# A change to a kernel

A Trainium2 kernel in Tile. Each change is traced through the code before it is run; then its result is given, and at the end why.

## The inputs

The reference program's inputs, by name, type and shape:

~~~text
x: float32 [12500, 64]
src: int32 [212500]
dst: int32 [212500]
edge_attr_8: float32 [212500, 8]
edge_type_16: int32 [212500]
L0_gnn_weight: float32 [16, 64, 64]
L1_gnn_W1: float32 [136, 64]
L1_gnn_b1: float32 [64]
L1_gnn_W2: float32 [64, 64]
L1_gnn_b2: float32 [64]
~~~

## The kernel

This version passes the check below. Parts that the changes do not touch are left out, as marked.

~~~python
from contextlib import ExitStack, contextmanager
import numpy as np
import concourse.bacc as bacc
import concourse.bass as bass
import concourse.tile as tile
from concourse import mybir
from concourse._compat import with_exitstack
from concourse.bass_utils import run_bass_kernel_spmd
from concourse.masks import make_identity, make_upper_triangular
F32 = mybir.dt.float32
BF16 = mybir.dt.bfloat16
I32 = mybir.dt.int32
# ... lines 13 to 16 left out
PSUM = bass.MemoryType.PSUM
DRAM = bass.MemoryType.DRAM
P = 128
N = 12500
D = 64
R = 16
EA = 8
# ... lines 24 to 35 left out
DA = D + 1
G = 4
W = 40
WT = 12
RW = R * WT
RH = R // 2
HW = RH * WT
AHEAD = 128
BS = 2
AHEAD2 = BS * P
NTC = -(-(E - N) // P)
NGC = -(-NTC // G)
ROW = 208
WIN = 224
CL = 202
PARTS = EP // (P * ROW)
RAWG = 8
RAWT = RAWG * G
RAWE = RAWT * P
CUT = 28
SHIFT = RAWG - CUT // G
NG1 = NGC + SHIFT
UPTO = [0, 188, 384, 580, 776, 972, 1168, 1364, 2 * -(-NTC // 2)]
PMAX = max(b - a for a, b in zip(UPTO, UPTO[1:]))
EC = EP - N + P * 8 // 5 + 7
LROW = 416
LWIN = 672
LN = 32
LPARTS = EP // (P * LROW)
KWIN = 432
KCL = 400
SUB = 16
IN_SUB = 3
LOOPS_UPTO = [0, 2560, 5632, 8704, NB * P]
SRC = 1 << 14
MOVE = 1 << 19
L1_PE, L1_ADD = (2, 1), (5, 2)
L2_Z, L2_HID, L2_PE, L2_ADD = (3, 1), (4, 1), (6, 1), (9, 1)
BEGIN = 8
def turns(lag, n, early=lambda g: 0, before=0):
    most, least = lag
    of = {}
    for g in range(n):
        of.setdefault(max(early(g), g - before + max(least, min(most, most - (g - (n - 40)) // 4))), []).append(g)
    return of
NW = NB * P + W
SLACK = 2
SN = BS * P
NFIN = NB // BS + 1
BLOCKS = [(BS * k, BS) for k in range(NFIN - 2)] + [(NB - 2, 1), (NB - 1, 1)]
NREG = NFIN - 3
FIN = [8 * (k + 1) + SLACK - 1 for k in range(NREG)] + [384, 388, NGC - 1]
STEP = [sum(f < g for f in FIN) for g in range(NGC)]
FIN1 = [8 * (k + 1) + SLACK - 1 + SHIFT for k in range(NREG)] + [384 + SHIFT, 388 + SHIFT, NG1 - 1]
STEP1 = [sum(f < g for f in FIN1) for g in range(NG1)]
def bounds():
    least, most = [(0, 0)], [(0, 0)]
    for k in range(NFIN - 1):
        b0, nb = BLOCKS[k]
        end = (b0 + nb) * P
        x = (FIN1[k] + 1 - SHIFT) * G * P
        least.append((x + end, end))
        ahead = end + AHEAD - WT
# ... lines 99 to 109 left out
WE = W + EA
# ... lines 111 to 116 left out
SB = 8
# ... lines 118 to 122 left out
REC = 4 + EA
def bc(ap, axis, n, shape):
    return ap.unsqueeze(axis).to_broadcast(shape)
# ... lines 126 to 128 left out
):
    nc = tc.nc
    V, S, G_, T = nc.vector, nc.scalar, nc.gpsimd, nc.tensor
# ... lines 132 to 138 left out
    attr_c = dram.tile([EC * EA, 1], F32, name="attr_c")
    attr_l = dram.tile([NB * P * EA, 1], F32, name="attr_l")
    turned_c = dram.tile([NGC * G * EA, P], F32, name="turned_c")
    turned_l = dram.tile([NB * EA, P], F32, name="turned_l")
# ... lines 143 to 173 left out
    def layer_norm(pool, x3, b0, nb, name):
# ... lines 175 to 177 left out
        V.tensor_tensor(h, x3[:, b0 : b0 + nb, :], bc(mv[:, :, 0], 2, D, shape), op=ALU.subtract)
        V.scalar_tensor_tensor(h, h, 0.0, bc(rs, 2, D, shape), op0=ALU.max, op1=ALU.mult)
# ... lines 180 to 193 left out
    def front(pool, xf):
        for k, nb in enumerate(FRONT):
# ... lines 196 to 199 left out
            last = V.scalar_tensor_tensor(off, mv[:, :, 0], -1.0, rs, op0=ALU.mult, op1=ALU.mult)
# ... lines 201 to 203 left out
            if on_s < nb:
                v = slice(on_s, nb)
                shape = [P, nb - on_s, D]
                V.tensor_tensor(x_b[:, v, :], x_b[:, v, :], bc(mv[:, v, 0], 2, D, shape), op=ALU.subtract)
                V.scalar_tensor_tensor(x_b[:, v, :], x_b[:, v, :], 0.0, bc(rs[:, v], 2, D, shape), op0=ALU.max, op1=ALU.mult)
            nc.sync.dma_start(h_rows.rearrange("(p j) c -> p j c", p=P)[:, j0 : j0 + nb, :], x_b)
            yield last
    def in_order():
        with ExitStack() as c2:
# ... lines 213 to 215 left out
            prep = c3.enter_context(tc.tile_pool(name="prep", bufs=2))
# ... lines 217 to 285 left out
            w1c = own.tile([EA, D], F32, name="w1c")
            hid_l = [own.tile([P, BS, DA], F32, name=f"hid_l{k}") for k in range(2)]
# ... lines 288 to 299 left out
            def weights():
# ... lines 301 to 306 left out
                Q_.dma_start(attr_l[N * EA :, :].rearrange("(n c) o -> n (c o)", c=EA), zero[: NB * P - N, :EA])
# ... lines 308 to 336 left out
            def places_of(c, psA):
# ... lines 338 to 354 left out
                if c == 0:
                    e = prep.tile([EARLY * 2, 2, P], I32, name="p_e", bufs=1)
                    V_.tensor_single_scalar(e, q[: EARLY * 2, :, :, 0], SRC - 1, op=ALU.bitwise_and)
                    Q_.dma_start(src_e[:, :], e.rearrange("r i e -> r (i e)"))
                yield from take(bank)
                turned = psA.tile([P, 2, PMAX // 2], F32, name="hT", bufs=1)
                for i in range(2):
                    T_.transpose(turned[:, i, :n], d[:n, i, :], ident[:n, :n])
                yield from rest(2)
                S_.copy(local[:, b0 : b0 + nt].rearrange("p (r i) -> p i r", i=2), turned[:, :, :n])
                bank.clear()
                yield
            def rows_of(t, q, h, w, n):
                return bass.AP(tensor=t.tensor, offset=t.offset + (q * P + h) * LROW * w, ap=[[2 * LROW * w, P // 2], [1, n * w]])
            def load_halves(to, t, q, w, n, at=0):
                for h in range(2):
                    of = rows_of(t, q, h, w, n)
                    if at:
                        of = bass.AP(tensor=of.tensor, offset=of.offset + at * w, ap=[list(a) for a in of.ap])
                    Q_.dma_start(to[h * P // 2 : (h + 1) * P // 2], of)
            def first_halves(q):
                f = prep.tile([P // 2, 2], I32, name="r_first")
                Q_.dma_start(f, bass.AP(tensor=dst.tensor, offset=dst.offset + q * P * LROW, ap=[[2 * LROW, P // 2], [LROW, 2]]))
# ... lines 378 to 384 stand in the diff
                load_halves(d, dst, q, 1, KWIN + 1)
                load_halves(a, attr, q, EA, KWIN)
                d0 = prep.tile([P, 1], F32, name="k_d0")
                few = prep.tile([P, 1], F32, name="k_few")
# ... lines 389 to 397 stand in the diff
                yield
                V_.tensor_tensor(m, past[:, 1:], past[:, :KWIN], op=ALU.is_equal)
                yield
                V_.tensor_tensor(v, m, past[:, :KWIN], op=ALU.mult)
                yield
                V_.tensor_single_scalar(next(odds_of), past[:, KWIN - 1 : KWIN], float(KWIN - 1 - KCL), op=ALU.is_gt)
                V_.tensor_single_scalar(few, past[:, LROW : LROW + 1], float(LROW - KCL), op=ALU.is_lt)
                V_.scalar_tensor_tensor(next(odds_of), d[:, LROW : LROW + 1], float(N), few, op0=ALU.is_lt, op1=ALU.mult)
                V_.scalar_tensor_tensor(at, place_c[:, q, :], 2.0, firsts, op0=ALU.mult, op1=ALU.subtract)
                V_.tensor_scalar(at, at, 0.0, float(EC - KCL), op0=ALU.max, op1=ALU.min)
                V_.tensor_single_scalar(to, at, float(EA), op=ALU.mult)
                yield
# ... lines 410 to 415 stand in the diff
                        V_.copy_predicated(
                            a3[:, e0:e1], wide(move[:, e0 + n : e1 + n], [P, e1 - e0, EA]), a3[:, e0 + n : e1 + n]
                        )
                        yield
                    if k < 4:
                        V_.copy_predicated(v[:, : KWIN - n], move[:, n:], v[:, n:])
                    yield
# ... lines 423 to 429 stand in the diff
                load_halves(d, dst, q, 1, LWIN + 1)
# ... lines 431 to 443 stand in the diff
                yield from rest(12)
                V_.tensor_copy(d0, d[:, :1])
                V_.tensor_scalar(past, d, d0, None, op0=ALU.subtract)
                yield
                V_.tensor_tensor(few, past[:, SUB::SUB], base, op=ALU.subtract)
                V_.scalar_tensor_tensor(gaps, few, float(IN_SUB), few, op0=ALU.is_gt, op1=ALU.mult, accum_out=next(odds_of))
                V_.tensor_single_scalar(to, firsts, float(NB * P - LN), op=ALU.min)
                V_.tensor_scalar(to, to, 0.0, float(EA), op0=ALU.max, op1=ALU.mult)
                yield
                t3 = t.rearrange("p (b e) -> p b e", e=SUB)
                p3 = past[:, :LWIN].rearrange("p (b e) -> p b e", e=SUB)
                V_.tensor_tensor(t3, bc(base, 2, SUB, shape), p3, op=ALU.subtract)
                yield
                V_.tensor_tensor(t3, t3, bc(iota_s[:, :SUB], 1, nsub, shape), op=ALU.add)
                yield
                ends = prep.tile([P, LWIN], F32, name="k_e", bufs=1)
                V_.tensor_tensor(ends, past[:, 1:], past[:, :LWIN], op=ALU.subtract)
                yield
                V_.tensor_tensor(v, t, ends, op=ALU.mult)
                yield
# ... lines 464 to 470 stand in the diff
                    es = slice(h * m * SUB, (h + 1) * m * SUB)
                    a = prep.tile([P, KWIN * EA], F32, name="k_a", bufs=1)
# ... lines 473 to 481 stand in the diff
                        )
                        yield
                        if k < 3:
                            V_.copy_predicated(v3[:, :, : SUB - n], m3[:, :, n:], v3[:, :, n:])
                        yield
                    S_.copy(
                        top[:, h * m * IN_SUB : (h + 1) * m * IN_SUB].rearrange("p (b j) c -> p b j c", j=IN_SUB),
                        a4[:, :, :IN_SUB].bitcast(F32),
                    )
                    yield
                top_i = top.bitcast(I32)
# ... lines 493 to 502 stand in the diff
            def turn(of, t0, n, into, psA):
                t = prep.tile([P, 16, EA], F32, name="u_in", bufs=3)[:, :n]
                words = of[t0 * P * EA : (t0 + n) * P * EA, :]
                Q_.dma_start(t, words.rearrange("(t p c) o -> p t (c o)", p=P, c=EA))
                yield
                yield from take(bank)
                by_c = psA.tile([P, P], F32, name="hT", bufs=1)[: n * EA]
                T_.transpose(by_c, t.rearrange("p t c -> p (t c)"), ident)
                yield
                o = prep.tile([P, P], F32, name="u_out", bufs=2)[: n * EA]
                S_.copy(o, by_c)
                bank.clear()
                Q_.dma_start(into[t0 * EA : (t0 + n) * EA, :], o)
                yield
            def turn_all(of, b0, b1, into, psA):
                parts = [turn(of, t, min(16, b1 - t), into, psA) for t in range(b0, b1, 16)]
                for a in parts[:2]:
                    next(a)
                for a, ahead in zip(parts, parts[2:] + [iter(())] * 2):
                    next(ahead, None)
                    yield from rest(2)
                    yield from a
            def turns_of_attrs(psA):
                while len(found) < LPARTS:
                    yield
                yield from turn_all(attr_l, 0, NB, turned_l, psA)
                for q in range(LPARTS):
# ... lines 530 to 540 stand in the diff
                rows, firsts = rows
                at = prep.tile([P // 2, 2], F32, name="c_at")
                to = prep.tile([P // 2, 2], I32, name="c_to")
                f = prep.tile([P, 3, WIN + 1], F32, name="c_f", bufs=1)
                v = prep.tile([P, WIN], I32, name="c_v", bufs=1)
                move = prep.tile([P, WIN], I32, name="c_move", bufs=1)
                w = prep.tile([P, CL, 2], I32, name="c_out")
                dst_w, src_w, typ_w = rows[:, 0, :], rows[:, 1, :WIN], rows[:, 2, :WIN]
                past, m, word = f[:, 0, :], f[:, 1, :WIN], f[:, 2, :WIN]
                V.tensor_copy(d0, dst_w[:, :1])
                V.tensor_scalar(past, dst_w, d0, None, op0=ALU.subtract)
                yield
                V.tensor_tensor(m, past[:, 1:], past[:, :WIN], op=ALU.is_equal)
                V.tensor_tensor(m, m, past[:, :WIN], op=ALU.mult)
                yield
                V.tensor_scalar(word, typ_w, 1.0, 0.0, op0=ALU.add, op1=ALU.max)
                V.tensor_scalar(word, word, float(R + 1), float(SRC), op0=ALU.min, op1=ALU.mult)
                yield
                V.tensor_tensor(word, word, src_w, op=ALU.add)
                V.scalar_tensor_tensor(v, m, float(MOVE), word, op0=ALU.mult, op1=ALU.add)
                yield
                V.tensor_single_scalar(next(odds_of), past[:, WIN - 1 : WIN], float(WIN - 1 - CL), op=ALU.is_gt)
                V.tensor_single_scalar(few, past[:, ROW : ROW + 1], float(ROW - CL), op=ALU.is_lt)
                V.scalar_tensor_tensor(
# ... lines 565 to 570 left out
                for k in range(5):
                    n = 1 << k
                    V.tensor_single_scalar(move, v, MOVE << k, op=ALU.bitwise_and)
                    V.copy_predicated(v[:, : WIN - n], move[:, n:], v[:, n:])
                    yield
                V.tensor_single_scalar(w[:, :, 0], v[:, :CL], MOVE - 1, op=ALU.bitwise_and)
                V.tensor_single_scalar(move[:, :CL], v[:, :CL], 19, op=ALU.logical_shift_right)
                yield
                V.tensor_scalar(w[:, :, 1], move[:, :CL], d0, None, op0=ALU.add)
# ... lines 580 to 592 left out
            def codes_raw():
# ... lines 594 to 605 left out
                V_.tensor_single_scalar(even, rel, 1, op=ALU.bitwise_and)
# ... lines 607 to 615 left out
                V_.scalar_tensor_tensor(d, even, -float(HW - WT // 2), d, op0=ALU.mult, op1=ALU.add)
                V_.scalar_tensor_tensor(d, d, float(1 + HW - WT), ok, op0=ALU.add, op1=ALU.mult)
# ... lines 618 to 638 left out
            def load_loops(q):
                w = prep.tile([P, 3, LWIN + 1], I32, name="l_in", bufs=1)
                Q_.dma_start(w, rows_l[q])
                return w, first_of(rows_l[q], Q_)
            def loops(q, rows, pauses=(8, 16)):
# ... lines 644 to 647 left out
                f = prep.tile([P, 4, LWIN + 1], F32, name="l_f", bufs=1)
                top = prep.tile([P, LN], F32, name="l_top")
                top_i = prep.tile([P, LN], I32, name="l_top_i")
                dst_w, src_w, typ_w = rows[:, 0, :], rows[:, 1, :LWIN], rows[:, 2, :LWIN]
                past, ends, key, typ = f[:, 0, :], f[:, 1, :LWIN], f[:, 2, :LWIN], f[:, 3, :LWIN]
# ... lines 653 to 655 left out
                V_.tensor_tensor(ends, past[:, 1:], past[:, :LWIN], op=ALU.subtract)
# ... lines 657 to 659 left out
                V_.tensor_scalar(key, past[:, :LWIN], -32.0, 32.0 * 64, op0=ALU.mult, op1=ALU.add)
# ... lines 661 to 676 left out
                V_.tensor_single_scalar(few, past[:, LWIN:], float(LN), op=ALU.is_lt)
                V_.scalar_tensor_tensor(next(odds_of), dst_w[:, LWIN:], float(N), few, op0=ALU.is_lt, op1=ALU.mult)
# ... lines 679 to 686 left out
                V_.tensor_copy(top_i, top)
                V_.tensor_single_scalar(top_i, top_i, 31, op=ALU.bitwise_and)
                V_.tensor_scalar(top, top_i, -1.0, None, op0=ALU.add)
# ... lines 690 to 704 left out
            def codes(c, q, row, psA, V, S, T, rest):
                b0, nt = UPTO[c], UPTO[c + 1] - UPTO[c]
                n = nt // 2
                i_ = prep.tile([PMAX // 2, 3, 2, P], I32, name="t_i", bufs=1)
# ... lines 709 to 717 left out
                low, rel, even = (i_[:n, k] for k in range(3))
                sf, d, ok = (f[:n, k] for k in range(3))
                V.tensor_single_scalar(low, word, SRC - 1, op=ALU.bitwise_and)
# ... lines 721 to 723 left out
                V.tensor_single_scalar(even, rel, 1, op=ALU.bitwise_and)
                yield
                V.tensor_tensor(d, q[:n, :, :, 1], bc(first_d, 2, P, [n, 2, P]), op=ALU.subtract)
# ... lines 727 to 730 left out
                V.scalar_tensor_tensor(d, even, -float(HW - WT // 2), d, op0=ALU.mult, op1=ALU.add)
# ... lines 732 to 737 left out
                V.scalar_tensor_tensor(d, d, float(1 + HW - WT), ok, op0=ALU.add, op1=ALU.mult)
# ... lines 739 to 746 left out
                turned = psA.tile([P, 2, 2, PMAX // 2], F32, name="hT", bufs=1)
# ... lines 748 to 761 left out
            def gather(table, idx, g, last):
                t = land.tile([P, G, D], F32, name="rows")
                tiles = [i for i in range(G) if g * G + i < last]
# ... lines 765 to 773 left out
            def relations(code, k, n):
                off = wk.tile([P, G, RW], BF16, name="off_r")
                oh = wk.tile([P, G, RW], F32, name="oh_r", bufs=L1_PE[0] + 2)
# ... lines 777 to 780 left out
            def windows(row, k, top, engine, n=RG):
                with behind(engine.engine):
                    _, vals = nc.values_load_multi_w_load_instructions(
# ... lines 784 to 787 left out
                        skip_runtime_bounds_check_because="no less than 0, and no more than the last place",
# ... lines 789 to 793 left out
            def finish(k, psA):
                t = tables[k % 2]
                b0, nb = BLOCKS[k]
                long = nb == BS
                x_b = wk.tile([P, BS, D], F32, name="x_b", bufs=2)[:, :nb]
# ... lines 799 to 806 left out
                turned = psA.tile([P, BS * P + BS * D], F32, name="pT", bufs=1)
                by_d = turned[:, : nb * P]
                pT = turned[:, BS * P :].rearrange("p (b d) -> p b d", d=D)
# ... lines 810 to 817 left out
                        )
                    if long:
                        yield from rest(2)
                yield from rest(2)
                both = wk.tile([P, BS * P], F32, name="both", bufs=1)
                S_.copy(both[:, : nb * P], by_d)
                yield from rest(2)
                for b in range(nb):
                    T_.matmul(pT[:, b, :], lhsT=both[:, b * P : (b + 1) * P], rhs=ident_2, start=True, stop=True)
                yield from rest(2)
                V_.tensor_tensor(x_b, x_b, pT[:, :nb, :], op=ALU.add)
                Q_.dma_start(x_mid[rows, :].rearrange("(b p) d -> p b d", p=P), x_b)
                st = wk.tile([P, nb, 6], F32, name="s_st")
                mv = wk.tile([P, nb, 2], F32, name="s_mv")
                rs = wk.tile([P, 2, nb], F32, name="s_rs")
                h = wk.tile([P, nb, D], F32, name="s_h")
                for i in range(nb):
                    V_.bn_stats(st[:, i, :], x_b[:, i, :])
                for i in range(nb):
                    V_.bn_aggr(mv[:, i, :], st[:, i, :])
                yield
                S_.activation(rs[:, 0, :], mv[:, :, 1], AF.Sqrt, bias=eps, scale=1.0)
                V_.tensor_tensor(h, x_b, bc(mv[:, :, 0], 2, D, [P, nb, D]), op=ALU.subtract)
                yield from rest(2)
# ... lines 842 to 848 stand in the diff
                hT = wk.tile([P, P], F32, name="hT")
# ... lines 850 to 858 stand in the diff
                        rhs=w1ab[i * D : (i + 1) * D].rearrange("i k o -> i (k o)"),
                        start=True,
                        stop=True,
                    )
                    pabs.append(pab)
                yield from rest(3)
                a = ab[:, 0, :nb, :] if b0 < NB - 2 else a_last[:, b0 - NB + 2 :][:, :nb]
                for i, pab in enumerate(pabs):
                    S_.copy(a[:, i, :], pab[:, 0, :])
                    V_.tensor_tensor(ab[:, 1, i, :], pab[:, 1, :], b1_bc, op=ALU.add)
                rows = slice(b0 * P, (b0 + nb) * P)
                for t, to in [(a, a_early)] * (b0 < NB - 2) + [(a, a_rows), (ab[:, 1, :nb, :], b_rows)]:
                    Q_.dma_start(to[rows, :].rearrange("(b p) d -> p b d", p=P), t)
                yield
            codes_of = {}
            def begin(k, psA):
                b0 = BLOCKS[k][0] + (1 if k else 0)
                n = min(b0 + 2, NB) - b0
                yield from some(tables[k % 2], AHEAD if k else 0, b0, n, psA)
            def some(t, at, b0, n, psA):
                if n <= 0:
                    return
                assert (b0 + n) * P <= LOOPS_UPTO[len(stored)]
                rows = slice(b0 * P, (b0 + n) * P)
                h = prep.tile([P, BS, D], F32, name="b_h", bufs=3)
                rel = prep.tile([P, BS * P], F32, name="b_rel", bufs=3)
# ... lines 885 to 888 left out
                turned = psA.tile([P, BS * P], F32, name="hT", bufs=1)
# ... lines 890 to 909 left out
                        bank.clear()
                    yield
            def verdict(psA):
                lim = prep.tile([1, 2, 2, max(len(LEAST), len(MOST))], I32, name="v_lim", bufs=1)
                bad_l = prep.tile([1, max(len(LEAST), len(MOST))], F32, name="v_bad_l", bufs=1)
                count = prep.tile([P, 1], F32, name="v_count", bufs=1)
                one = prep.tile([P, 1], F32, name="v_one", bufs=1)
                Q_.dma_start(lim[:, 0, :, : len(LEAST)], least.unsqueeze(0))
                Q_.dma_start(lim[:, 1, :, : len(MOST)], most.unsqueeze(0))
                V_.memset(one, 1.0)
                yield from rest(8)
                while len(closed) < LPARTS:
                    yield
                V_.tensor_scalar(first_row, first_row, 0.0, float(N), op0=ALU.max, op1=ALU.min)
                V_.tensor_tensor(place_row, first_row, place_row, op=ALU.subtract)
                yield
                V_.tensor_scalar(place_row, place_row, 0.0, float(SN + AHEAD2 - W), op0=ALU.max, op1=ALU.min)
                for k, (n, op) in enumerate(((len(LEAST), ALU.is_lt), (len(MOST), ALU.is_gt))):
                    V_.scalar_tensor_tensor(
                        bad_l[:, :n], lim[:, k, 0, :n], 0.0, lim[:, k, 1, :n], op0=ALU.add, op1=op,
                        accum_out=next(odds_of)[:1],
                    )
                assert not list(odds_of)
# ... lines 933 to 939 stand in the diff
                yield
            def chain(*parts):
                for part in parts:
                    yield from part
            def prepare(c, psA):
                rows = load_rows(c, Q_)
                yield from rest(6)
                yield from compact(c, rows, V_, rest)
                yield from rest(16)
                q, row = load_tiles(c, Q_)
                yield from rest(10)
                yield from codes(c, q, row, psA, V_, S_, T_, rest)
            def more_loops(q):
                rows = load_loops(q)
                yield from rest(8)
                yield from loops(q, rows)
            def beside_part(c, psA):
                if c == 0:
                    yield from weights()
                if c + 1 < PARTS:
                    yield from prepare(c + 1, psA)
                if c % 2 == 0 and c < 6:
                    yield from more_loops(c // 2 + 1)
                if c == 1:
                    yield from weights_of_attributes()
                yield from places_of(c, psA)
                if c == 5:
                    yield from sources_of_last(range(2), wk)
                if c + 1 == PARTS:
                    yield from verdict(psA)
            def first_layer(psA, loops_0):
                first_loops = loops(0, loops_0, (12, 4))
                for _ in range(16):
# ... lines 973 to 979 stand in the diff
                of_oh = turns((0, 0), NG1, lambda g: BEGIN + g // 2, RAWG)
                for g in range(RAWG):
                    rows_of[g], n_of[g] = raw_rows[g // 2][:, g % 2], G
                more = chain(codes_raw(), *(rows_raw(k) for k in range(RAWG // 2)))
                def part_of(g):
                    if g < RAWG:
                        return (raw_code, raw_places), g * G, RAWT
                    k = (g - SHIFT) * G
                    c = sum(k >= b for b in UPTO[1:])
                    return codes_of[c], k - UPTO[c], UPTO[c + 1] - UPTO[c]
                def products(g, i):
                    for half in range(2):
                        T_.matmul(
                            pa_of[g][half * D : (half + 1) * D, i, :],
                            lhsT=rows_of[g][:, i, :],
                            rhs=oh_of[g][:, i, half * HW : (half + 1) * HW],
                            start=True,
                            stop=True,
                        )
                def add(a, i):
                    k = a * G + i
                    if i < n_of[a]:
                        of, ka, n = part_of(a)
                        ka += i
# ... lines 1004 to 1007 left out
                        V_.tensor_tensor(to, to, pa_of[a][:, i, :].rearrange("p (r n) -> p r n", r=RH), op=ALU.add)
                at = {}
                for it in range(NG1 - RAWG + L1_ADD[1]):
                    g = it + RAWG
                    if g < NG1:
                        k = (g - SHIFT) * G
                        if it == 0 or k in UPTO:
                            c = sum(k >= b for b in UPTO[1:])
                            for _ in coming:
                                next(fresh, None)
                                next(turning, None)
                                next(aside, None)
                            coming = beside_part(c, psA)
                        rows_of[g], n_of[g] = gather(h_rows[:, :], src_c, g - SHIFT, NTC)
                    for g in of_oh.get(it, []):
                        of, k, _ = part_of(g)
                        oh_of[g] = relations(of[0], k, n_of[g])
                    if it < BEGIN:
                        for _ in range(G):
                            next(first_loops, None)
                        for _ in range(2):
                            next(more, None)
                        if it == BEGIN - 2:
                            for _ in first_loops:
                                pass
                            for _ in more:
                                pass
                            first_begin = [begin(0, psA), some(tables[0], SN, BS, 1, psA), begin(1, psA)]
                            for part in first_begin:
                                next(part)
                        if it == BEGIN - 1:
                            for _ in chain(*first_begin):
                                pass
                    now, adds = of_pe.get(it, []), of_add.get(it, [])
                    for g in now:
                        pa_of[g] = psA.tile([P, G, HW], F32, name="pa", bufs=4)
                    for j in range(max(len(now), len(adds))):
                        for i in range(G):
                            if j < len(now) and i < n_of[now[j]]:
                                products(now[j], i)
                            if j >= len(adds):
                                continue
                            a = adds[j]
                            add(a, i)
                            for _ in range(1 if a <= FIN1[NREG - 1] else 2 if a <= FIN1[NFIN - 2] else 3):
                                next(open_step, None)
                            next(fresh, None)
                            next(coming, None)
                            if i % 2:
                                next(aside, None)
                            next(turning, None)
                        if j < len(adds) and adds[j] in FIN1:
                            k = FIN1.index(adds[j])
                            for _ in open_step:
                                pass
                            for _ in fresh:
                                next(coming, None)
                                next(turning, None)
                            if k + 1 < NFIN:
                                go_on(k)
                            open_step = finish(k, psA)
                            if k + 2 < NFIN:
                                fresh = chain(rest(14), begin(k + 2, psA))
                for _ in coming:
                    next(aside, None)
                    next(turning, None)
                for _ in chain(aside, turning):
# ... lines 1075 to 1078 left out
            def load_mid(k):
                b0, nb = BLOCKS[k]
                mids[k] = wk2.tile([P, BS, D], F32, name="x_r", bufs=3)[:, :nb]
                Q_.dma_start(mids[k], x_mid[b0 * P : (b0 + nb) * P, :].rearrange("(b p) d -> p b d", p=P))
            loaded = {}
            def load_own(b):
                ab = wk2.tile([P, 2, BS, D], F32, name="o_ab", bufs=2)
                at = wk2.tile([EA, BS, P], F32, name="o_at", bufs=2)
                rows = slice(b * P, (b + BS) * P)
                for k, t in enumerate((a_rows, b_rows)):
                    Q_.dma_start(ab[:, k], t[rows, :].rearrange("(b p) d -> p b d", p=P))
                Q_.dma_start(at, turned_l[b * EA : (b + BS) * EA, :].rearrange("(t c) e -> c t e", c=EA))
                loaded[b] = ab, at
            def own_edges(b, t, col, ps):
                ab, at = loaded.pop(b)
                h = hid_l[b // BS % 2]
                both = ps.tile([P, 2 * BS * P], F32, name="po", bufs=1)
                po = both[:, BS * P :][:, : BS * D].rearrange("p (b d) -> p b d", d=D)
                for i in range(BS):
# ... lines 1098 to 1103 left out
                pl = both[:DA, : BS * P]
                for i in range(BS):
                    T_.matmul(pl[:, i * P : (i + 1) * P], lhsT=h[:, i, :], rhs=ident, start=True, stop=True)
                yield
                V_.tensor_copy(t[:, col : col + BS * P], pl)
                if b + BS < NB:
                    load_own(b + BS)
                yield
            def results(k, ps):
# ... lines 1113 to 1115 left out
                po = ps.tile([P, 2 * BS * P], F32, name="po", bufs=1)[:, : BS * D].rearrange("p (b d) -> p b d", d=D)
                for i in range(nb):
                    T_.matmul(po[:, i, :], lhsT=t[:, i * P : (i + 1) * P], rhs=w2b, start=True, stop=True)
                if nb == BS:
                    yield from rest(3)
                o = wk2.tile([P, BS, D], F32, name="o", bufs=3)
                V_.tensor_tensor(o[:, :nb, :], po[:, :nb, :], mids.pop(k), op=ALU.add)
                if nb == BS:
# ... lines 1124 to 1130 left out
                if k + 2 < NFIN:
                    b = BLOCKS[k + 2][0] + BS
# ... lines 1133 to 1137 left out
            def second_layer(ps):
# ... lines 1139 to 1143 left out
                open_step = chain(
                    own_edges(0, sums[0], 0, ps), own_edges(BS, sums[0], AHEAD2, ps), own_edges(2 * BS, sums[1], AHEAD2, ps)
                )
                a_of, n_of, oh_of, pz_of, hid_of, pa_of = {}, {}, {}, {}, {}, {}
                at, at_b = {}, {}
                of_z, of_hid, of_pe, of_add = (turns(lag, NGC) for lag in (L2_Z, L2_HID, L2_PE, L2_ADD))
                for it in range(NGC + L2_ADD[1]):
                    g = it
                    if g < NGC:
                        if g % RG == 0:
                            at_b.update(enumerate(windows(first_row, g, PAD_DST, Q_, min(RG, NGC - g)), g))
                        if g % RB == 0:
# ... lines 1156 to 1162 left out
                            Q_.dma_start(
                                of_edges[W:, : ng * G * P].rearrange("c (t e) -> c t e", e=P),
                                turned_c[g * G * EA : (g + ng) * G * EA, :].rearrange("(t c) e -> c t e", c=EA),
# ... lines 1166 to 1202 left out
                    for g in of_hid.get(it, []):
                        n = n_of[g]
                        if n:
# ... lines 1206 to 1209 left out
                            V_.tensor_tensor(
                                oh_of[g][:, :n, :],
                                bc(local[:, g * G : g * G + n], 2, W, [P, n, W]),
                                bc(iota_p, 1, n, [P, n, W]),
                                op=ALU.is_equal,
                            )
                    for g in of_pe.get(it, []):
                        n = n_of[g]
                        if n:
                            if g % 4 == 0:
                                pa = ps.tile([DA, 4, W], F32, name="pa", bufs=2)
                            pa_of[g] = pa[:, g % 4, :]
                            r, o = hid_of.pop(g), oh_of.pop(g)
                            for i in range(n):
                                T_.matmul(pa_of[g], lhsT=r[:, i, :], rhs=o[:, i, :], start=(i == 0), stop=(i == n - 1))
                    next(open_step, None)
                    for g in of_add.get(it, []):
                        if n_of[g]:
# ... lines 1228 to 1230 left out
                            V_.tensor_tensor(to, to, pa_of.pop(g), op=ALU.add)
# ... lines 1232 to 1241 left out
            with tc.tile_pool(name="own_ps1", bufs=1, space=PSUM) as psA:
# ... lines 1243 to 1252 left out
                for _ in codes(0, q, row, psA, V, S, T, lambda n: ()):
# ... lines 1254 to 1262 left out
                first_layer(psA, loops_0)
# ... lines 1264 to 1266 left out
            with tc.tile_pool(name="own_ps2", bufs=1, space=PSUM) as psB:
                second_layer(psB)
    def in_any_order():
        with ExitStack() as c0:
# ... lines 1271 to 1284 left out
            with ExitStack() as c1:
                big = c1.enter_context(tc.tile_pool(name="p1big", bufs=1))
                wk = c1.enter_context(tc.tile_pool(name="p1wk", bufs=2))
                ps1 = c1.enter_context(tc.tile_pool(name="p1ps1", bufs=1, space=PSUM))
# ... lines 1289 to 1311 left out
                V.tensor_single_scalar(dst_i, dst_i, P - 1, op=ALU.bitwise_and)
# ... lines 1313 to 1330 left out
                def one_hot(t0):
                    oh = wk.tile([P, OB, NB], BF16, name="oh", bufs=3)
                    V.tensor_tensor(
                        oh,
                        bc(hi[:, t0 : t0 + OB], 2, NB, [P, OB, NB]),
                        bc(iota_b, 1, OB, [P, OB, NB]),
# ... lines 1337 to 1363 left out
                V.tensor_tensor(ends, bc(jt, 2, NB, [P, JT, NB]), bc(tot[:, 2, :], 1, JT, [P, JT, NB]), op=ALU.is_ge)
# ... lines 1365 to 1380 left out
                def relation_products(b):
# ... lines 1382 to 1384 left out
                    hT_p = ps1.tile([D, P], F32, name="hT_p")
                    T.transpose(hT_p, h[:, b % LB, :], ident)
                    hT = wk.tile([D, P], F32, name="hT")
                    S.copy(hT, hT_p)
# ... lines 1389 to 1404 left out
                for q in range(n_batches):
                    t0 = q * OB
                    if q % CB == 0:
                        cs = slice(t0, t0 + CB * OB)
                        at = wk.tile([P, CB * OB, EA], F32, name="at")
# ... lines 1410 to 1453 left out
                    V.tensor_single_scalar(si[:, 1, :], si[:, 0, :], P - 1, op=ALU.bitwise_and)
# ... lines 1455 to 1473 left out
            def targets(pool, rc, j0):
                oh = pool.tile([P, SB, P], F32, name="ohn", bufs=2)
                V.tensor_tensor(
                    oh,
                    bc(rc[:, j0 : j0 + SB, 2].bitcast(F32), 2, P, [P, SB, P]),
                    bc(iota_n, 1, SB, [P, SB, P]),
# ... lines 1480 to 1492 left out
            def block_offsets(sb, k, engine):
                w = (D, DA)[k]
                _, vals = nc.values_load_multi_w_load_instructions(
# ... lines 1496 to 1499 left out
                    skip_runtime_bounds_check_because="clamped to the last block where it is made",
                )
                return vals
            with ExitStack() as c2:
                wk = c2.enter_context(tc.tile_pool(name="p2wk", bufs=2))
                ps = c2.enter_context(tc.tile_pool(name="p2ps", bufs=3, space=PSUM))
                for sb in range(NSB):
# ... lines 1507 to 1511 left out
                    pa = ps.tile([P, SB, D], F32, name="pa")
                    for i in range(SB):
                        T.matmul(pa[:, i, :], lhsT=oh[:, i, :], rhs=msg[:, i, :], start=True, stop=True)
                    at_x = block_offsets(sb, 0, ENG.DVE)
                    for i in range(SB):
                        to = x_sb[:, bass.ds(at_x[i], D)]
                        V.tensor_tensor(to, to, pa[:, i, :], op=ALU.add)
# ... lines 1519 to 1524 left out
            w1c = late.tile([SB * EA, SB, D], F32, name="w1c")
            V.memset(w1c, 0.0)
            for i in range(SB):
                nc.scalar.dma_start(w1c[i * EA : (i + 1) * EA, i, :], w1[2 * D :])
# ... lines 1529 to 1533 left out
            with ExitStack() as c3:
                wk = c3.enter_context(tc.tile_pool(name="p3wk", bufs=2))
                ps = c3.enter_context(tc.tile_pool(name="p3ps", bufs=2, space=PSUM))
                LB = 14
                for b0 in range(0, NB, LB):
                    h = layer_norm(wk, x3, b0, LB, "s")
                    a_st = wk.tile([P, LB, D], F32, name="a_st")
                    for b in range(0, LB, 2):
                        hT_p = ps.tile([D, 2, P], F32, name="hT_p")
                        for k in range(2):
                            T.transpose(hT_p[:, k, :], h[:, b + k, :], ident)
                        hT = wk.tile([D, 2, P], F32, name="hT")
                        S.copy(hT, hT_p)
                        pab = ps.tile([P, 2, 2, D], F32, name="pab")
                        for k in range(2):
                            T.matmul(
                                pab[:, k].rearrange("p s d -> p (s d)"),
# ... lines 1551 to 1555 left out
                        S.copy(a_st[:, b : b + 2, :], pab[:, :, 0, :])
                        V.tensor_tensor(
                            b_sb[:, (b0 + b) * D : (b0 + b + 2) * D].rearrange("p (k d) -> p k d", k=2),
                            pab[:, :, 1, :],
                            bc(b1_bc, 1, 2, [P, 2, D]),
# ... lines 1561 to 1563 left out
            with ExitStack() as c4:
                wk = c4.enter_context(tc.tile_pool(name="p4wk", bufs=2))
                ps1 = c4.enter_context(tc.tile_pool(name="p4ps1", bufs=1, space=PSUM))
                ps = c4.enter_context(tc.tile_pool(name="p4ps", bufs=2, space=PSUM))
# ... lines 1568 to 1570 left out
                for sb in range(NSB):
# ... lines 1572 to 1576 left out
                    atT_p = ps1.tile([SB * EA, P], F32, name="atT_p")
                    at8 = wk.tile([P, SB, EA], F32, name="at8")
                    S.copy(at8, rc[:, j0 : j0 + SB, 4:].bitcast(F32))
                    T.transpose(atT_p, at8.rearrange("p j w -> p (j w)"), ident)
                    atT = wk.tile([SB * EA, P], F32, name="atT")
# ... lines 1582 to 1605 left out
            with ExitStack() as c5:
                wk = c5.enter_context(tc.tile_pool(name="p5wk", bufs=3))
                ps = c5.enter_context(tc.tile_pool(name="p5ps", bufs=2, space=PSUM))
# ... lines 1609 to 1630 left out
def kernel(x, src, dst, edge_attr_8, edge_type_16, L0_gnn_weight, L1_gnn_W1, L1_gnn_b1, L1_gnn_W2, L1_gnn_b2):
# ... lines 1632 to 1642 left out
        at = order[:, None] * row + np.arange(width + 1)
# ... lines 1644 to 1647 left out
        at, limit = np.array(of, np.int32).T
        return np.stack([dst_p[at], limit.astype(dst_p.dtype)])
    arrays = {
# ... lines 1651 to 1656 left out
        "rows_l": rows(LPARTS, LROW, LWIN),
# ... lines 1658 to 1681 left out
~~~

## The check

Each version is built for the chip and then run in the instruction-level simulator with its race detector on. The run must end, and the outputs must be finite and agree with the reference within bounds. A version can fail by a data race, a semaphore race, a deadlock, NaN or inf, wrong values, a read of memory that it has not written, or a refusal by the build. The simulator fills memory that was never written with NaN and refuses most reads of bytes that still belong to an earlier tile. Tile gives a tile its slot at its first write; tiles of one tag take their slots in the order in which the code first writes them, while other ready work may be reordered; a deadlock over slots is found when the kernel is built.

## Change 1, to the kernel above

~~~diff
--- before.py
+++ after.py
@@ -378,7 +378,7 @@
                 return f
             def wide(mask, shape):
                 return mask.unsqueeze(len(shape) - 1).to_broadcast(shape)
-            def kept(q):
+            def kept(q, psA):
                 firsts = first_halves(q)
                 d = prep.tile([P, LWIN + 1], I32, name="k_d", bufs=1)[:, : KWIN + 1]
                 a = prep.tile([P, KWIN * EA], F32, name="k_a", bufs=1)
@@ -389,9 +389,8 @@
                 at = prep.tile([P // 2, 2], F32, name="k_at")
                 to = prep.tile([P // 2, 2], I32, name="k_to")
                 f = prep.tile([P, 2, LWIN + 1], F32, name="k_f", bufs=1)
-                i_ = prep.tile([P, 2, LWIN], I32, name="k_i", bufs=1)
+                v = prep.tile([P, LWIN], I32, name="k_i", bufs=1)[:, :KWIN]
                 past, m = f[:, 0, : KWIN + 1], f[:, 1, :KWIN]
-                v, move = i_[:, 0, :KWIN], i_[:, 1, :KWIN]
                 yield from rest(12)
                 V_.tensor_copy(d0, d[:, :1])
                 V_.tensor_scalar(past, d, d0, None, op0=ALU.subtract)
@@ -410,6 +409,7 @@
                 a3 = a.rearrange("p (e c) -> p e c", c=EA).bitcast(I32)
                 for k in range(5):
                     n = 1 << k
+                    move = psA.tile([P, KWIN], I32, name="move", bufs=1)
                     V_.tensor_single_scalar(move, v, n, op=ALU.bitwise_and)
                     half = KWIN // 2
                     for e0, e1 in ((0, half), (half, KWIN - n)):
@@ -423,7 +423,7 @@
                 yield from store(attr_c, to, a[:, : KCL * EA], rest)
                 closed.append(q)
             closed, found = [], []
-            def loop_attrs(q):
+            def loop_attrs(q, psA):
                 nsub = LWIN // SUB
                 firsts = first_halves(q)
                 d = prep.tile([P, LWIN + 1], I32, name="k_d", bufs=1)
@@ -431,13 +431,12 @@
                 d0 = prep.tile([P, 1], F32, name="k_d0")
                 to = prep.tile([P // 2, 2], I32, name="k_to")
                 f = prep.tile([P, 2, LWIN + 1], F32, name="k_f", bufs=1)
-                i_ = prep.tile([P, 2, LWIN], I32, name="k_i", bufs=1)
+                v = prep.tile([P, LWIN], I32, name="k_i", bufs=1)
                 c_ = prep.tile([P, 2, nsub], F32, name="k_c", bufs=1)
                 v2f = prep.tile([P, nsub, IN_SUB], F32, name="k_v2f", bufs=1)
-                v2 = prep.tile([P, 2, nsub * IN_SUB], I32, name="k_v2", bufs=1)
+                v2 = prep.tile([P, nsub * IN_SUB], I32, name="k_v2", bufs=1)
                 top = prep.tile([P, nsub * IN_SUB, EA], F32, name="k_top", bufs=1)
                 past, t = f[:, 0, :], f[:, 1, :LWIN]
-                v, move = i_[:, 0, :], i_[:, 1, :]
                 base = past[:, :LWIN:SUB]
                 few, gaps = c_[:, 0, :], c_[:, 1, :]
                 shape = [P, nsub, SUB]
@@ -464,7 +463,7 @@
                 V_.scalar_tensor_tensor(gaps, iota_s[:, :nsub], float(IN_SUB), base, op0=ALU.mult, op1=ALU.subtract)
                 shape2 = [P, nsub, IN_SUB]
                 V_.tensor_tensor(v2f, bc(few, 2, IN_SUB, shape2), bc(iota_s[:, :IN_SUB], 1, nsub, shape2), op=ALU.is_gt)
-                V_.tensor_tensor(v2[:, 0].rearrange("p (b j) -> p b j", j=IN_SUB), v2f, bc(gaps, 2, IN_SUB, shape2), op=ALU.mult)
+                V_.tensor_tensor(v2.rearrange("p (b j) -> p b j", j=IN_SUB), v2f, bc(gaps, 2, IN_SUB, shape2), op=ALU.mult)
                 yield
                 for h in range(2):
                     m = nsub // 2
@@ -473,9 +472,10 @@
                     load_halves(a[:, : m * SUB * EA], attr, q, EA, m * SUB, h * m * SUB)
                     yield from rest(14)
                     a4 = a[:, : m * SUB * EA].rearrange("p (b e c) -> p b e c", e=SUB, c=EA).bitcast(I32)
-                    v3, m3 = (x_[:, es].rearrange("p (b e) -> p b e", e=SUB) for x_ in (v, move))
+                    v3 = v[:, es].rearrange("p (b e) -> p b e", e=SUB)
                     for k in range(4):
                         n = 1 << k
+                        m3 = psA.tile([P, KWIN], I32, name="move", bufs=1)[:, : m * SUB].rearrange("p (b e) -> p b e", e=SUB)
                         V_.tensor_single_scalar(m3, v3, n, op=ALU.bitwise_and)
                         V_.copy_predicated(
                             a4[:, :, : SUB - n], wide(m3[:, :, n:], [P, m, SUB - n, EA]), a4[:, :, n:]
@@ -493,10 +493,11 @@
                 last = nsub * IN_SUB
                 for k in range(7):
                     n = 1 << k
-                    V_.tensor_single_scalar(v2[:, 1], v2[:, 0], n, op=ALU.bitwise_and)
-                    V_.copy_predicated(top_i[:, : last - n], wide(v2[:, 1, n:], [P, last - n, EA]), top_i[:, n:])
+                    move = psA.tile([P, KWIN], I32, name="move", bufs=1)[:, :last]
+                    V_.tensor_single_scalar(move, v2, n, op=ALU.bitwise_and)
+                    V_.copy_predicated(top_i[:, : last - n], wide(move[:, n:], [P, last - n, EA]), top_i[:, n:])
                     if k < 6:
-                        V_.copy_predicated(v2[:, 0, : last - n], v2[:, 1, n:], v2[:, 0, n:])
+                        V_.copy_predicated(v2[:, : last - n], move[:, n:], v2[:, n:])
                     yield
                 yield from store(attr_l, to, top[:, :LN].rearrange("p s c -> p (s c)"), rest)
                 found.append(q)
@@ -530,11 +531,11 @@
                     while len(closed) <= q:
                         yield
                     yield from turn_all(attr_c, UPTO[2 * q], UPTO[2 * q + 2], turned_c, psA)
-            def attrs():
+            def attrs(psA):
                 for q in range(LPARTS):
-                    yield from loop_attrs(q)
+                    yield from loop_attrs(q, psA)
                 for q in range(LPARTS):
-                    yield from kept(q)
+                    yield from kept(q, psA)
             def compact(c, rows, V, rest):
                 d0 = prep.tile([P, 1], F32, name="c_d0")
                 few = prep.tile([P, 1], F32, name="c_few")
@@ -842,7 +843,7 @@
                 V_.reciprocal(rs[:, 1, :], rs[:, 0, :])
                 V_.scalar_tensor_tensor(h, h, 0.0, bc(rs[:, 1, :], 2, D, [P, nb, D]), op0=ALU.max, op1=ALU.mult)
                 yield from rest(3)
-                hT_p = psA.tile([P, P], F32, name="pab", bufs=2)
+                hT_p = psA.tile([P, P], F32, name="pab", bufs=1)
                 rows = nb * D
                 T_.transpose(hT_p[:rows, :], h.rearrange("p k d -> p (k d)"), ident)
                 yield from rest(2)
@@ -850,9 +851,10 @@
                 S_.copy(hT[:rows, :], hT_p[:rows, :])
                 yield from rest(2)
                 ab = wk.tile([P, 2, BS, D], F32, name="ab")
+                both_ab = psA.tile([P, BS, 2, D], F32, name="pab", bufs=1)
                 pabs = []
                 for i in range(nb):
-                    pab = psA.tile([P, 2, D], F32, name="pab", bufs=2)
+                    pab = both_ab[:, i]
                     T_.matmul(
                         pab.rearrange("p s d -> p (s d)"),
                         lhsT=hT[i * D : (i + 1) * D, :],
@@ -933,7 +935,7 @@
                 V_.tensor_single_scalar(odds, odds, 0.0, op=ALU.not_equal)
                 V_.tensor_reduce(count, odds, axis=AX.X, op=ALU.add)
                 yield from rest(4)
-                all_p = psA.tile([1, 1], F32, name="pab", bufs=2)
+                all_p = psA.tile([1, 1], F32, name="pab", bufs=1)
                 T_.matmul(all_p, lhsT=one, rhs=count, start=True, stop=True)
                 yield from rest(4)
                 V_.tensor_copy(flag, all_p)
@@ -973,7 +975,7 @@
                     next(first_loops)
                 first_begin = []
                 open_step, coming, fresh = iter(()), iter(()), iter(())
-                aside, turning = attrs(), turns_of_attrs(psA)
+                aside, turning = attrs(psA), turns_of_attrs(psA)
                 n_of, oh_of, rows_of, pa_of = {}, {}, {}, {}
                 of_pe = turns(L1_PE, NG1, lambda g: BEGIN + 1 + g // 2, RAWG)
                 of_add = turns(L1_ADD, NG1, lambda g: BEGIN + 2 + g // 2, RAWG)
~~~

### Trace

1. The hunks, in order.
- `kept(q, psA)`: new argument.
- `kept`: `k_i` shrinks from `[P, 2, LWIN]` to `[P, LWIN]`; `move` leaves SBUF.
- `kept` loop: `move` becomes a PSUM tile `[P, KWIN]` I32, tag `move`, `bufs=1`, one per trip.
- `loop_attrs(q, psA)`: new argument.
- `loop_attrs`: `k_i` and `k_v2` lose their second plane.
- The write of `v2` drops the index `[:, 0]`.
- Four-trip loop: `m3` is a view of a PSUM `move` tile.
- Seven-trip loop: the mask `v2[:, 1]` becomes a PSUM `move` tile.
- `attrs(psA)` passes the pool on.
- `finish`: `hT_p`, tag `pab`, goes from `bufs=2` to `bufs=1`.
- `finish`: the two `pab` tiles become slices `both_ab[:, i]` of one tile `[P, BS, 2, D]`.
- `verdict`: `all_p`, tag `pab`, `bufs=1`.
- `first_layer`: `attrs(psA)`.

2. PSUM banks of the printed tags in `psA`. `hT` holds at most `[P, 2, 2, 98]` fp32, 1568 bytes: one bank. `pT` holds 256 + 128 = 384 fp32: one bank. `pa` holds `G * HW` = 4 × 96 = 384 fp32, four slots: four banks. Before, `pab` took two, a total of 8. After, `pab` takes one (`both_ab` is 256 fp32, 1024 bytes) and `move` one (432 × 4 = 1728 bytes, under 2048). The total is again 8. SBUF use only shrinks.

3. Are the operands of `move` legal? The writer `V_.tensor_single_scalar(move, v, n, op=ALU.bitwise_and)` is a VectorE write of a 4-byte dtype into PSUM, which the Trainium skill's page "PSUM — Partial Sum Buffer" allows. That page also limits a VectorE instruction to one tensor input from PSUM. In each `copy_predicated` the mask alone is in PSUM; `a3`, `a4`, `top_i`, `v`, `v3` and `v2` are `prep` tiles in SBUF. One PSUM input each.

4. Extents of `move`. In `kept` all 432 columns are written. With `half` = 216, trip k = 0 reads `move[:, 1:217]` and `move[:, 217:432]`; k = 2 reads 4:220 and 220:432; k = 4 reads 16:232 and 232:432. In `loop_attrs`, `nsub` = 672 / 16 = 42 and `m` = 21, so `m3` covers 336 columns, written whole and read as `m3[:, :, n:]` for n = 1, 2, 4, 8. The last loop has `last` = 126; `move` is written over 126 columns and read from n = 1 up to n = 64. Every read lies inside what the same trip wrote.

5. Can the single `move` slot deadlock? `attrs` runs `loop_attrs` and `kept` one after the other, so one generator uses the tag. Each trip's last reader, `V_.copy_predicated(v[:, : KWIN - n], move[:, n:], v[:, n:])` or its sibling, is traced before the next trip's `tensor_single_scalar`. Writer and readers are all on VectorE, and the `yield`s between them admit no other user of the tag. The slot passes on cleanly.

6. The `pab` slot inside one `finish`. `T_.transpose(hT_p[:rows, :], ...)` takes the slot, `S_.copy(hT[:rows, :], hT_p[:rows, :])` is its only reader, and the first matmul into `both_ab` needs `hT` in any case. The next `finish` begins only after `for _ in open_step: pass` has drained this one, so its `hT_p` follows the `S_.copy(a[:, i, :], ...)` and `V_.tensor_tensor(ab[:, 1, i, :], ...)` readers.

7. The `pab` slot between `finish` and `verdict`. These two generators are interleaved as `open_step` and `coming`. `all_p` is written by a matmul and read four yields later by `V_.tensor_copy(flag, all_p)`. With one slot, a cycle here needs a reader or a later write of the holder to wait, through a queue or through data, on the write that wants the slot. If `all_p` is traced between `both_ab`'s matmuls and its readers, those readers are on ScalarE and VectorE and do not depend on `all_p`. If `all_p` precedes the transpose into `hT_p`, the copy to `flag` needs only `all_p` through data. The exact interleaving depends on `rest` and `behind`, whose bodies are left out. The printed lines do not show a certain cycle.

8. The two matmuls into `both_ab`, as to accumulation. For `nb` = 2, trip i = 0 writes columns 0:128 and trip i = 1 columns 128:256 of one bank, both with `start=True, stop=True`. The second `first_mm` clears the written-bits of the whole bank but not the data, and neither result is accumulated onto later. Both halves are written before the loop over `pabs` reads `pab[:, 0, :]` and `pab[:, 1, :]`. For the last two blocks `nb` = 1, and only `both_ab[:, 0]` is written and read.

9. The same two matmuls, as to row tiles. Trip 0 has `lhsT=hT[0:64, :]` and `rhs=w1ab[0:64]`; trip 1 has `lhsT=hT[64:128, :]` and `rhs=w1ab[64:128]`. The Trainium skill's page "TensorE: Matmul & The Clock Gate" says that the row of the tile position comes from the partition where `lhsT` and `rhs` start, and that matmuls in distinct row groups run concurrently. So these are row tiles at 0 and 64. Both have 128 output columns of `hT`, so both write all 128 partitions, every quadrant. Before, each `pab` was a live tile of its own, in its own bank. After, both land in the one bank of `both_ab`. The Trainium skill's page "PSUM — Partial Sum Buffer" says that different row tiles may not access one bank at the same time, that software must synchronise them, and that two such writes of one tiling mode into one bank and quadrant raise the collision error at 4 or more fp32 columns per matmul.

10. Does anything order the two? The loop `for i in range(nb)` has no `yield` and no other instruction between the matmuls. Trip 1 reads nothing that trip 0 writes, and the columns are disjoint. Tile gives two TensorE instructions queue order only, which fixes their start and end order but lets different row tiles overlap. The first call, `finish(0, psA)`, has `nb` = `BS` = 2, so the pair occurs at the first finished block and at every long block after it. This is an unordered pair of writes to one PSUM bank.

11. For contrast, `products` writes both halves of `pa_of[g]` from the same `lhsT=rows_of[g][:, i, :]` into different partitions, which are column tiles. The `pT[:, b, :]` matmuls use `both` over all 128 partitions, one row tile. The readers of `both_ab` on ScalarE and VectorE share a bank within one tensor, a pair that Tile serialises.

12. Weighing. Space, operands, extents and the `move` slot close. The slot cycle of step 7 is possible only through unseen lines; it would be met first, at the build, but is not shown. The row-tile pair of steps 9 and 10 is certain on every schedule. The forecast is a PSUM bank conflict between the two matmuls into `both_ab`, reported as a data race at the first `finish`.

Verdict before the run: it fails with a data race (chance of passing: 10 in 100).

### Result

The version failed with a data race.

~~~text
PsumBankConflict: PSUM bank conflict (core 0): PE WRITE(pab_1898) and the earlier PE WRITE(pab_1898) both use PSUM bank 6, partitions 0-31, and nothing orders them: the earlier instruction is PE instruction #184 and engine PE is only synchronized with PE instructions through #175. PSUM collision: two Tensor Engine matmuls from different row tiles (stationary operands at SBUF partitions 0 and 64, tiling mode 64x128) write the same PSUM bank quadrant (partitions 0-127 and 0-127) without ordering. The PE array runs different row tiles of one tiling mode concurrently; on trn2 this is NRT error 1004 (PSUM_COLLISION) at 4 or more fp32 columns per matmul and silently wrong sums at 1-2 columns.
Prior Instruction I-1899 :  PE Matmult wait:S[Activation_49]>=240 out=[dt.float32@pab_1898_set:[[256, 128], [1, 128]]] in=[dt.float32@w1ab_150_set:[[128, 64], [1, 128]], dt.float32@hT_1888_set:[[128, 64], [1, 128]]] start_tensor_calc=True stop_tensor_calc=True tile_size=(64, 128) tile_position=(0, 0) 
Current Instruction I-1900 :  PE Matmult wait:S[DMAHW7_49]>=96 out=[dt.float32@pab_1898_set+128:[[256, 128], [1, 128]]] in=[dt.float32@w1ab_150_set+8192:[[128, 64], [1, 128]], dt.float32@hT_1888_set+8192:[[128, 64], [1, 128]]] start_tensor_calc=True stop_tensor_calc=True tile_size=(64, 128) tile_position=(64, 0) 
~~~

## Trying a fix

Step 9 found this fault, and step 10 its missing order. I-1899 and I-1900 are trips 0 and 1 into `both_ab` (`pab_1898`, columns 0 and 128), from row tiles (0, 0) and (64, 0), in bank 6. A repair must put both stationary operands on one row tile; one transpose per block does that.

~~~diff
--- before.py
+++ after.py
@@ -844,10 +844,10 @@
                 V_.scalar_tensor_tensor(h, h, 0.0, bc(rs[:, 1, :], 2, D, [P, nb, D]), op0=ALU.max, op1=ALU.mult)
                 yield from rest(3)
-                hT_p = psA.tile([P, P], F32, name="pab", bufs=1)
-                rows = nb * D
-                T_.transpose(hT_p[:rows, :], h.rearrange("p k d -> p (k d)"), ident)
+                hT_p = psA.tile([D, BS, P], F32, name="pab", bufs=1)
+                for i in range(nb):
+                    T_.transpose(hT_p[:, i, :], h[:, i, :], ident)
                 yield from rest(2)
-                hT = wk.tile([P, P], F32, name="hT")
-                S_.copy(hT[:rows, :], hT_p[:rows, :])
+                hT = wk.tile([D, BS, P], F32, name="hT")
+                S_.copy(hT[:, :nb, :], hT_p[:, :nb, :])
                 yield from rest(2)
                 ab = wk.tile([P, 2, BS, D], F32, name="ab")
@@ -858,6 +858,6 @@
                     T_.matmul(
                         pab.rearrange("p s d -> p (s d)"),
-                        lhsT=hT[i * D : (i + 1) * D, :],
-                        rhs=w1ab[i * D : (i + 1) * D].rearrange("i k o -> i (k o)"),
+                        lhsT=hT[:, i, :],
+                        rhs=w1ab[:D].rearrange("i k o -> i (k o)"),
                         start=True,
                         stop=True,
~~~

Both matmuls now start at partition 0, and both transposes read all 128 partitions, so each pair shares one row tile. `hT_p` takes 1024 bytes, still one bank, total 8. `hT` grows by 512 bytes a slot, against 3192 bytes that `k_i` and `k_v2` gave up. The two halves of `w1ab` are likely copies. The remaining risk is the single `pab` slot shared with `verdict`, or a fault in the `move` tiles that the first stop hid. Chance of passing: 83 in 100.

The patched version passed the check.

The run confirms that with both matmuls on one row tile the check passes and the values agree; it was not run on a chip. The patch cures the fault and keeps `both_ab`, `move` and the single `pab` slot. It gives up the joint transpose and the concurrent row tiles. "A repair must put both stationary operands on one row tile" is false: emptying each product before the next matmul would also order them. That the halves of `w1ab` are copies was a guess at left-out lines; the agreement of the outputs with the reference bears it out.

## Why change 1 failed

The rule that decides is in the Trainium skill's page "PSUM — Partial Sum Buffer": different row tiles may not access one bank at once, and software must order them. Before the change each product had a `pab` tile of its own, with `bufs=2`; both were live until the loop over `pabs`, and two live tiles never share a bank. A chip would be harmed too: at 128 columns per matmul, that page gives error 1004 when the writes overlap.

The trace in hindsight. The forecast was right. Step 9 decided it, by reading row tiles 0 and 64 from the start partitions of `hT` and `w1ab`; step 10 found nothing that orders them. The figure 98 in step 2 is not supported: `PMAX` also takes the last difference of `UPTO`, which depends on `NTC` and so on lines left out. `hT` still fits one bank, since the version was built with the other tags taking seven. Step 2 summed the printed tags alone, and step 7 left the slot cycle on `pab` open because `rest` and `behind` are left out. The failing version was built and ran as far as the conflict. The patched version, with the same tags and slots in `psA`, ran to the end, which settles both: the banks sufficed and no slot deadlock arose. It keeps the PSUM `move` tile, so steps 3 to 5 hold in the simulator.

To carry over. When separate PSUM tiles are merged into slices of one tile, check the start partitions of `lhsT` and `rhs` in the matmuls that write them. Matmuls from different row tiles of one tiling mode must not share a bank and quadrant unless something beyond queue order separates them, even on disjoint columns.
